# Per-tile handling of the last two FFN units: gate product, high/low split and down projection across the Activation, Vector and Tensor engines

A Trainium2 kernel in raw Bass, reviewed for correctness before it was run.

## The reference

~~~python
import numpy as np
import jax
import jax.numpy as jnp
def _softmax(x, axis=-1):
    return jax.nn.softmax(x, axis=axis)
def _gelu(x):
    return jax.nn.gelu(x, approximate=True)
def _silu(x):
    return jax.nn.silu(x)
def _sigmoid(x):
    return jax.nn.sigmoid(x)
def _layernorm(x, axis=-1, eps=1e-05):
    m = jnp.mean(x, axis=axis, keepdims=True)
    v = jnp.var(x, axis=axis, keepdims=True)
    return (x - m) / jnp.sqrt(v + eps)
def _scatter_add(tgt, idx, src, axis=0):
    return tgt.at[idx].add(src)
def _segment_sum(src, seg, n):
    return jax.ops.segment_sum(src, seg, n)
kernel_name = 'mk_xattn_ffn_d1_seqx_r8_facbec'
def setup_inputs(seed: int=0):
    np.random.seed(seed)
    _w = jnp.asarray
    def _rec_inputs():
        import jax
        import jax.numpy as jnp
        _rk = jax.random.key(seed)
        x = 0.0003765 + 1 * jax.random.normal(jax.random.fold_in(_rk, 1), (4, 256, 128), jnp.float32)
        _lenS = 256 - jax.random.randint(jax.random.fold_in(_rk, 7), (4,), 0, max(1, 256 // 4) + 1, jnp.int32)
        _lenS2 = 512 - jax.random.randint(jax.random.fold_in(_rk, 8), (4,), 0, max(1, 512 // 4) + 1, jnp.int32)
        _ctx_1024P = jax.random.normal(jax.random.fold_in(_rk, 11), (4, 16, 128), jnp.float32)
        _ctx_1024c = jax.random.dirichlet(jax.random.fold_in(_rk, 511), 0.3 * jnp.ones((16,), jnp.float32), (4, 512))
        _ctx_1024t = jnp.einsum('bsk,bkd->bsd', _ctx_1024c, _ctx_1024P)
        _ctx_1024t = _ctx_1024t * jax.lax.rsqrt(jnp.mean(jnp.square(_ctx_1024t)) + 1e-12) * 0.953939
        ctx_1024 = -0.000292821 + 1.00034 * (_ctx_1024t + 0.3 * jax.random.normal(jax.random.fold_in(_rk, 611), (4, 512, 128), jnp.float32))
        _validS = jnp.arange(256)[None, :] < _lenS[:, None]
        _validS2 = jnp.arange(512)[None, :] < _lenS2[:, None]
        _causal = jnp.tril(jnp.ones((256, 256), dtype=bool))
        mask_Bx1xSxS2_ik1 = jnp.where(jnp.broadcast_to(_validS2[:, None, None, :], (4, 1, 256, 512)), 1, 0).astype(jnp.int32)
        return (x, ctx_1024, mask_Bx1xSxS2_ik1)
    x, ctx_1024, mask_Bx1xSxS2_ik1 = _rec_inputs()
    def _L0_xattn_setup():
        import jax, jax.numpy as jnp
        import numpy as np
        HEADS = 16
        key = jax.random.key(seed)
        k1, k2, k3, k4, k5, k6 = jax.random.split(key, 6)
        N, L, E = (2, 256, 128)
        return {'values': jax.random.normal(k1, (N, L, E), dtype=jnp.float32), 'key': jax.random.normal(k2, (N, L, E), dtype=jnp.float32), 'query': jax.random.normal(k3, (N, L, E), dtype=jnp.float32), 'mask': jax.random.randint(k4, (N, 1, L, L), 0, 2, dtype=jnp.int32), 'W_out': jax.random.normal(k5, (E, E), dtype=jnp.float32) / np.sqrt(E), 'b_out': jax.random.normal(k6, (E,), dtype=jnp.float32) * 0.01}
    _L0_xattn_all = _L0_xattn_setup()
    _L0_xattn_in = {k: v for k, v in _L0_xattn_all.items() if k in ('W_out', 'b_out')}
    del _L0_xattn_all
    def _L0_ffn_setup():
        import jax, jax.numpy as jnp
        import numpy as np
        DIM = 128
        INTER = 256
        E = 8
        TOPK = 2
        ROUTE_SCALE = 1.0
        def _mlp(x, w1, w2, w3):
            h = jax.nn.silu(x @ w1.T) * (x @ w3.T)
            return h @ w2.T
        key = jax.random.key(seed)
        ks = jax.random.split(key, 10)
        s_in = 0.02
        return {'x': jax.random.normal(ks[0], (4, 256, DIM), dtype=jnp.float32), 'gate_w': jax.random.normal(ks[1], (E, DIM), dtype=jnp.float32) * s_in, 'gate_bias': jax.random.normal(ks[2], (E,), dtype=jnp.float32) * 0.01, 'w1': jax.random.normal(ks[3], (E, INTER, DIM), dtype=jnp.float32) * s_in, 'w2': jax.random.normal(ks[4], (E, DIM, INTER), dtype=jnp.float32) * s_in, 'w3': jax.random.normal(ks[5], (E, INTER, DIM), dtype=jnp.float32) * s_in, 'sw1': jax.random.normal(ks[6], (INTER, DIM), dtype=jnp.float32) * s_in, 'sw2': jax.random.normal(ks[7], (DIM, INTER), dtype=jnp.float32) * s_in, 'sw3': jax.random.normal(ks[8], (INTER, DIM), dtype=jnp.float32) * s_in}
    _L0_ffn_all = _L0_ffn_setup()
    _L0_ffn_in = {k: v for k, v in _L0_ffn_all.items() if k in ('gate_w', 'gate_bias', 'w1', 'w2', 'w3', 'sw1', 'sw2', 'sw3')}
    del _L0_ffn_all
    return {'x': x, 'ctx_1024': ctx_1024, 'mask_Bx1xSxS2_ik1': mask_Bx1xSxS2_ik1, 'L0_xattn_W_out': _L0_xattn_in['W_out'], 'L0_xattn_b_out': _L0_xattn_in['b_out'], 'L0_ffn_gate_w': _L0_ffn_in['gate_w'], 'L0_ffn_gate_bias': _L0_ffn_in['gate_bias'], 'L0_ffn_w1': _L0_ffn_in['w1'], 'L0_ffn_w2': _L0_ffn_in['w2'], 'L0_ffn_w3': _L0_ffn_in['w3'], 'L0_ffn_sw1': _L0_ffn_in['sw1'], 'L0_ffn_sw2': _L0_ffn_in['sw2'], 'L0_ffn_sw3': _L0_ffn_in['sw3']}
def reference(x, ctx_1024, mask_Bx1xSxS2_ik1, L0_xattn_W_out, L0_xattn_b_out, L0_ffn_gate_w, L0_ffn_gate_bias, L0_ffn_w1, L0_ffn_w2, L0_ffn_w3, L0_ffn_sw1, L0_ffn_sw2, L0_ffn_sw3):
    import jax
    import jax.numpy as jnp
    def _L0_xattn_ref(values, key, query, mask, W_out, b_out):
        import jax, jax.numpy as jnp
        import numpy as np
        HEADS = 16
        N, Lq, E = query.shape
        Lk = key.shape[1]
        H = HEADS
        D = E // H
        q = query.reshape(N, Lq, H, D)
        k = key.reshape(N, Lk, H, D)
        v = values.reshape(N, Lk, H, D)
        energy = jnp.einsum('nqhd,nkhd->nhqk', q, k)
        energy = jnp.where(mask == 0, jnp.float32(-1e+20), energy)
        attn = jax.nn.softmax(energy / np.float32(np.sqrt(D)), axis=3)
        out = jnp.einsum('nhqk,nkhd->nqhd', attn, v).reshape(N, Lq, H * D)
        return out @ W_out.T + b_out
    def _L0_ffn_ref(x, gate_w, gate_bias, w1, w2, w3, sw1, sw2, sw3):
        import jax, jax.numpy as jnp
        import numpy as np
        DIM = 128
        INTER = 256
        E = 8
        TOPK = 2
        ROUTE_SCALE = 1.0
        def _mlp(x, w1, w2, w3):
            h = jax.nn.silu(x @ w1.T) * (x @ w3.T)
            return h @ w2.T
        shape = x.shape
        xt = x.reshape(-1, DIM)
        T = xt.shape[0]
        logits = xt @ gate_w.T
        scores = jax.nn.softmax(logits.astype(jnp.float32), axis=-1)
        original_scores = scores
        biased = scores + gate_bias
        _, indices = jax.lax.top_k(biased, TOPK)
        weights = jnp.take_along_axis(original_scores, indices, axis=1)
        weights = (weights * ROUTE_SCALE).astype(x.dtype)
        combine = (jax.nn.one_hot(indices, E, dtype=weights.dtype) * weights[..., None]).sum(axis=1)
        y = jnp.zeros_like(xt)
        for e in range(E):
            y = y + _mlp(xt, w1[e], w2[e], w3[e]) * combine[:, e:e + 1]
        z = _mlp(xt, sw1, sw2, sw3)
        return (y + z).reshape(shape)
    x = x + _L0_xattn_ref(ctx_1024, ctx_1024, _layernorm(x, axis=-1), mask_Bx1xSxS2_ik1, L0_xattn_W_out, L0_xattn_b_out)
    x = x + _L0_ffn_ref(_layernorm(x, axis=-1), L0_ffn_gate_w, L0_ffn_gate_bias, L0_ffn_w1, L0_ffn_w2, L0_ffn_w3, L0_ffn_sw1, L0_ffn_sw2, L0_ffn_sw3)
    return x
_drawn_inputs = setup_inputs
def setup_inputs(seed=0):
    import zlib
    import numpy as np
    out = dict(_drawn_inputs(seed))
    spreads = {}
    factors = {'L0_xattn_b_out': 5.72,
     'L0_ffn_gate_w': 8.0,
     'L0_ffn_gate_bias': 8.0,
     'L0_ffn_w1': 8.0,
     'L0_ffn_w2': 8.0,
     'L0_ffn_w3': 8.0,
     'L0_ffn_sw1': 8.0,
     'L0_ffn_sw2': 8.0,
     'L0_ffn_sw3': 8.0}
    for name, (base, spread) in spreads.items():
        noise = np.random.default_rng([zlib.crc32(name.encode()), seed]).standard_normal(out[name].shape)
        drawn = base * np.exp(spread * noise) if base else spread * noise
        out[name] = jnp.asarray(drawn.astype(out[name].dtype))
    for name, factor in factors.items():
        out[name] = (out[name] * factor).astype(out[name].dtype)
    return out
~~~

## The kernel before

This version passed the check below.

Parts that the change does not touch are left out, as marked.

~~~python
from contextlib import ExitStack
import numpy as np
import concourse.bass as bass
from concourse import mybir
F32 = mybir.dt.float32
BF16 = mybir.dt.bfloat16
I32 = mybir.dt.int32
U32 = mybir.dt.uint32
F32R = mybir.dt.float32r
ALU = mybir.AluOpType
ACT = mybir.ActivationFunctionType
AX = mybir.AxisListType
P = 128
B, SQ, D, SK = 4, 256, 128, 512
HEADS, DH = 16, 8
GH = 4
GROUPS = HEADS // GH
STEPS = B * GROUPS
KT = SK // P
QT = SQ // P
TOK = B * SQ
TT = TOK // P
E, INTER, TOPK = 8, 256, 2
MT = INTER // P
HALF = 512
NHALF = TOK // HALF
HT = HALF // P
EPS = 1e-5
MASKED = -99957650920014020608.0
SCALE = 1.0 / float(np.sqrt(DH))
LOWEST = -3.0e38
MINUS_ONES = 0xBF80BF80
K_PARTS = [0, 0, 0, 1, 1, 2]
Q_PARTS = [0, 1, 2, 0, 1, 0]
SLOTS = len(K_PARTS)
SHIFT_ROW = 64
SUM_ROW = DH
C_ID, C_MEAN, C_ONE, C_LT = 0, P, 2 * P, 3 * P
C_W = 3 * P + E * E
W_SLOTS = 5
UNITS = ([(e, 0) for e in range(W_SLOTS)] + [(e, 1) for e in range(1, W_SLOTS)]
         + [(e, h) for e in range(W_SLOTS, E + 1) for h in range(NHALF)] + [(0, 1)])
LAST = len(UNITS) - 1
LAG = 2
def routed(v):
    return sum(e > 0 for e, _ in UNITS[:v])
def split_behind(v):
    e = W_SLOTS + (v - W_SLOTS - LAG) // 2
    return e if v >= W_SLOTS + LAG and (v - W_SLOTS - LAG) % 2 == 0 and e <= E else None
def slot(e):
    return 1 + (e - 1) % (W_SLOTS - 1) if e else 0
def last_unit(e):
    return max(v for v, (f, _) in enumerate(UNITS) if f == e)
def half_units(h):
    return [v for v, (_, g) in enumerate(UNITS) if g == h]
def build(nc, xT, ctxT, ctx, mask, wo, bo, gateT, gbias, ffn, cst, outT, comb):
    with ExitStack() as st:
        def sb(name, shape, dt=F32):
            return st.enter_context(nc.sbuf_tensor(name, shape, dt))
        def sem(name):
            return st.enter_context(nc.semaphore(name))
        def sems(name, n=2):
            return [sem(f"{name}{i}") for i in range(n)]
        cs = sb("cs", [P, C_W])
        ident = cs[:, C_ID:C_ID + P]
        mean_w = cs[:, C_MEAN:C_MEAN + P]
        ones = cs[:, C_ONE:C_ONE + P]
        lower = cs[:, C_LT:C_LT + E * E]
        identb = sb("identb", [P, 2, P], BF16)
        xt = sb("xt", [P, TOK])
        kT = sb("kT", [P, B, SK])
        vN = sb("vN", [P, B * KT, D])
        mask_i = sb("mask_i", [P, 2 * QT, SK], I32)
        mask_b = sb("mask_b", [P, B * QT, SK], BF16)
        wo_sb = sb("wo_sb", [P, D])
        bo_sb = sb("bo_sb", [P, 1])
        gate_sb = sb("gate_sb", [P, E])
        gb_sb = sb("gb_sb", [P, E])
        k_part = sb("k_part", [P, 3, SK], BF16)
        q_part = sb("q_part", [P, 3, SQ], BF16)
# ... lines 81 to 118 left out
        w_p += [[words[:, 3 * INTER * (2 * i + r):3 * INTER * (2 * i + r + 1)] for r in range(2)] for i in range(2)]
        g_p = [[sb(f"g_p{i}_{r}", [P, MT, HALF], F32R) for r in range(2)] for i in range(2)]
        def reuse(i):
            return prob[0][:, i].rearrange("p j q -> p (j q)")
        sil = [reuse(0), reuse(1)]
        gat = [reuse(2), reuse(3)]
        cb = [prob[1][:, i, 0:HALF // SQ].rearrange("p j q -> p (j q)") for i in range(3)]
        ps = st.enter_context(nc.psum_tensor("ps", [P, 8, 512], F32))
        MAXB, PVB, MISC = 4, 6, 7
        H3 = [2, 4]
        def H1(v):
            return 0 if v else MAXB
        YB = 6
        cst_in, x0_in, x_in, k0_in, k_in, v_in, m0_in, m_in, wo_in, gate_in = [
            sem(n) for n in "cst_in x0_in x_in k0_in k_in v_in m0_in m_in wo_in gate_in".split()]
        k_stacked, q_stacked, shift_in = sems("k_stacked"), sems("q_stacked"), sems("shift_in")
        stack_zero, ones_ok = sems("stack_zero"), sems("ones_ok")
        identb_ok, v_placed, v_zero, mask_ok = sem("identb_ok"), sem("v_placed"), sem("v_zero"), sem("mask_ok")
        kp_chain, kp_ok, qp_chain, qp_ok = sem("kp_chain"), sem("kp_ok"), sem("qp_chain"), sem("qp_ok")
        max_scored, max_taken = sem("max_scored"), sem("max_taken")
        sp_chain, sp_ok, srow_ok = sem("sp_chain"), sem("sp_ok"), sem("srow_ok")
        scored, exp_ok = sem("scored"), sem("exp_ok")
        pv_ok, pv_copied, pvt_ok, rsum_ok, on_ok = sem("pv_ok"), sem("pv_copied"), sem("pvt_ok"), sem("rsum_ok"), sem("on_ok")
        misc_written, oT_ok, x1_ok = sem("misc_written"), sem("oT_ok"), sem("x1_ok")
        dif_ok, sq_ok, var_ok = sems("dif_ok"), sems("sq_ok"), sems("var_ok")
        rstd_ok, diag_ok, norm_ok = sems("rstd_ok"), sems("diag_ok"), sems("norm_ok")
        xh_ok, xl_ok = sem("xh_ok"), sem("xl_ok")
        lg_ok, r_chain, ex_in, ex_ok, cw_ok, cwT_ok = (
            sem("lg_ok"), sem("r_chain"), sem("ex_in"), sem("ex_ok"), sem("cw_ok"), sem("cwT_ok"))
        comb_out = sem("comb_out")
        cb_in = sems("cb_in", 3)
        w_in = sems("w_in")
        wh_ok, wl_ok = sem("wh_ok"), sem("wl_ok")
        h1_ok, h3_ok, sil_ok, scaled_ok = sem("h1_ok"), sem("h3_ok"), sem("sil_ok"), sem("scaled_ok")
        gat_ok, gh_ok, gl0_ok, gl_ok, y_ok, ot_ok, out_done = (
            sem("gat_ok"), sem("gh_ok"), sem("gl0_ok"), sem("gl_ok"), sem("y_ok"), sem("ot_ok"), sem("out_done"))
        def low_ready(v):
            return (gl_ok, v) if v else (gl0_ok, 1)
        def misc_ops(n, u, place):
            b, g = divmod(n, GROUPS)
            at = (g, u, place)
            ops = []
            if (u, place) == (1, "a") and n + 1 < STEPS:
                ops.append(("shift", n + 1))
            if (n, u, place) == (0, 0, "b"):
                ops.append(("bc1", 1))
            if b + 2 < B:
                ops += {(3, 0, "b"): [("mean1", b + 2)], (3, 2, "a"): [("var1", b + 2)],
                        (3, 3, "b"): [("bc1", b + 2)]}.get(at, [])
            if b:
                ops += {(1, 0, "a"): [("oT", b - 1)], (1, 0, "b"): [("wout", b - 1)], (1, 2, "a"): [("mean2", b - 1)],
                        (1, 3, "a"): [("var2", b - 1)], (2, 0, "b"): [("bc2", b - 1)],
                        (2, 2, "a"): [("gate", b - 1)]}.get(at, [])
            if (n, u, place) == CWT0:
                ops.append(("cwT", 0))
            return ops
        ROUTE0 = (GROUPS * 3 + 2, 0)
        CWT0 = (GROUPS * 3 + 3, 0, "b")
        VALUES_AT = {0: (0, 1), 1: (2, 3)}
        TURN_AT = 3
        SPLIT_AT = [(4, 1), (5, 0), (9, 0), (13, 0), (14, 1)]
        misc_all = [("mean1", 0), ("var1", 0), ("bc1", 0), ("mean1", 1), ("shift", 0), ("var1", 1)]
        for n in range(STEPS):
            for u in range(KT):
                misc_all += misc_ops(n, u, "a") + misc_ops(n, u, "b")
        misc_all += [(w, B - 1) for w in ("oT", "wout", "mean2", "var2", "bc2", "gate")] + [("cwT", 1)]
        misc_at = {op: i for i, op in enumerate(misc_all)}
        block = st.enter_context(nc.Block())
        @block.sync
        def _(sp):
# ... lines 189 to 191 left out
            def stack(b):
                i = b % 2
                if b >= 2:
                    sp.wait_ge(scored, KT * GROUPS * (b - 1))
                else:
                    sp.wait_ge(stack_zero[i], 2)
                sp.wait_ge(kp_ok, b + 1)
# ... lines 199 to 219 left out
            def load_cb(v):
                e, h = UNITS[v]
                k = routed(v)
                if k >= 3:
                    sp.wait_ge(scaled_ok, k - 2)
                sp.dma_start(cb[k % 3], comb[e - 1:e, HALF * h:HALF * (h + 1)].broadcast_to([P, HALF])
                             ).then_inc(cb_in[k % 3], 16)
            def store_comb(h):
                sp.wait_ge(cwT_ok, h + 1)
                sp.dma_start(comb[:, HALF * h:HALF * (h + 1)].rearrange("e (t p) -> e t p", p=P), cwT[:]
                             ).then_inc(comb_out, 16)
                sp.wait_ge(comb_out, 16 * (h + 1))
# ... lines 232 to 238 left out
            store_comb(1)
            for v in range(W_SLOTS, LAST):
                load_cb(v)
                if split_behind(v) and split_behind(v) < E:
                    load_w(split_behind(v) + 1)
            for h in range(NHALF):
                sp.wait_ge(ot_ok, h + 1)
                sp.dma_start(outT[:, h * HALF:(h + 1) * HALF], x1[:, h * HALF:(h + 1) * HALF]).then_inc(out_done, 16)
            sp.wait_ge(out_done, 16 * NHALF)
        @block.scalar
        def _(act):
# ... lines 250 to 266 left out
            def shift_row(n):
                b, g = divmod(n, GROUPS)
                act.wait_ge(misc_written, misc_at["shift", n] + 1)
                if n >= 2:
                    act.wait_ge(shift_in[n % 2], 16 * (n // 2))
                nc.scalar.copy(s_row[:, n % 2, :], ps[0:3 * GH, MISC, 0:SQ // 2].bitcast(BF16)).then_inc(srow_ok, 1)
                act.wait_ge(srow_ok, n + 1)
                if g == 0 and b >= 2:
# ... lines 275 to 281 left out
            def pv_copy(n):
                act.wait_ge(pv_ok, n + 1)
                if n:
                    act.wait_ge(pvt_ok, n)
                nc.scalar.copy(pv_sb[:], ps[:, PVB, 0:SQ]).then_inc(pv_copied, 1)
            def oT_copy(b):
                act.wait_ge(misc_written, misc_at["oT", b] + 1)
                nc.scalar.copy(oT[:], ps[:, MISC, 0:SQ]).then_inc(oT_ok, 1)
            def cwT_copy(h):
                act.wait_ge(misc_written, misc_at["cwT", h] + 1)
                if h:
                    act.wait_ge(comb_out, 16 * h)
                nc.scalar.copy(cwT[:], ps[0:E * HT, MISC, 0:P]).then_inc(cwT_ok, 1)
            def route_exp(h):
                act.wait_ge(ex_in, h + 1)
                nc.scalar.activation(ex[:], ex[:], ACT.Exp).then_inc(ex_ok, 1)
            def x_high(b):
                act.wait_ge(norm_ok[1], b + 1)
                c = slice(SQ * b, SQ * (b + 1))
                nc.scalar.copy(xn2_p[0][:, c], xn2[:, c]).then_inc(xh_ok, 1)
            def w_high(e):
                act.wait_ge(w_in[e % 2], 16 * (e // 2 + 1))
                if e == 3:
                    act.wait_ge(scored, KT * GROUPS * (B - 1))
                if e >= W_SLOTS:
                    act.wait_ge(y_ok, last_unit(e - W_SLOTS + 1) + 1)
                nc.scalar.copy(w_p[slot(e)][0], w_raw[e % 2][:]).then_inc(wh_ok, 1)
            def misc_use(what, i):
                if what == "shift":
# ... lines 311 to 321 left out
            for n in range(STEPS):
                for u in range(KT):
# ... lines 324 to 327 left out
                    nc.scalar.activation(prob[n % 2][:, u].rearrange("p j q -> p (j q)"),
                                         ps[:, bank:bank + 2, :].rearrange("p a q -> p (a q)"),
                                         ACT.Exp, scale=SCALE).then_inc(exp_ok, 1)
                    for op in misc_ops(n, u, "a"):
# ... lines 332 to 340 left out
            def silu(v):
                act.wait_ge(h1_ok, v + 1)
                if v >= 2:
                    act.wait_ge(gat_ok, v - 1)
                nc.scalar.activation(sil[v % 2], ps[:, H1(v):H1(v) + MT, :].rearrange("p m t -> p (m t)"),
                                     ACT.Silu).then_inc(sil_ok, 1)
            def gate_high(v):
                act.wait_ge(gat_ok, v + 1)
                if v >= 2:
                    act.wait_ge(y_ok, v - 1)
                nc.scalar.copy(g_p[v % 2][0][:].rearrange("p m t -> p (m t)"), gat[v % 2]).then_inc(gh_ok, 1)
            pv_copy(STEPS - 1)
            silu(0)
            oT_copy(B - 1)
            silu(1)
            square(1, B - 1)
            gate_high(0)
            gate_high(1)
            silu(2)
            x_high(B - 1)
            route_exp(1)
            silu(3)
            gate_high(2)
            silu(4)
            gate_high(3)
            cwT_copy(1)
            for v in range(5, LAST):
                silu(v)
                gate_high(v - 1)
                if split_behind(v):
                    w_high(split_behind(v))
            act.wait_ge(gat_ok, LAST - 1)
            for m in range(MT):
                act.wait_ge(h1_ok, LAST + m + 1)
                nc.scalar.activation(sil[LAST % 2][:, HALF * m:HALF * (m + 1)], ps[:, m, :], ACT.Silu).then_inc(sil_ok, 1)
                if m == 0:
                    gate_high(LAST - 1)
            act.wait_ge(y_ok, LAST - 1)
            for m in range(MT):
                act.wait_ge(gat_ok, LAST + m + 1)
                nc.scalar.copy(g_p[LAST % 2][0][:, m, :], gat[LAST % 2][:, HALF * m:HALF * (m + 1)]).then_inc(gh_ok, 1)
        @block.gpsimd
        def _(pool):
            G = nc.gpsimd
            G.memset(mhalf[:], -0.5).then_inc(v_zero, 1)
            G.memset(k_st[0][:].bitcast(U32), 0).then_inc(stack_zero[0], 1)
            pool.wait_ge(stack_zero[0], 2)
            G.memset(k_st[0][SHIFT_ROW:SHIFT_ROW + 3, :, :].bitcast(U32), MINUS_ONES).then_inc(ones_ok[0], 1)
            pool.wait_ge(ones_ok[0], 1)
            pool.wait_ge(v_zero, 1)
            def power(i, b):
                pool.wait_ge(var_ok[i], b + 1)
                G.tensor_tensor(rstd[i][:], vareps[i][:], mhalf[:], ALU.pow).then_inc(rstd_ok[i], 1)
            def split_q(b):
                pool.wait_ge(norm_ok[0], b + 1)
                pool.wait_ge(q_stacked[(b - 1) % 2], 16 * SLOTS * ((b - 1) // 2 + 1))
                G.tensor_copy(q_part[:, 0, :], qn[:]).then_inc(qp_chain, 1)
                pool.wait_ge(qp_chain, 3 * b + 1)
                G.tensor_tensor(q_rest[:], qn[:], q_part[:, 0, :], ALU.subtract).then_inc(qp_chain, 1)
                pool.wait_ge(qp_chain, 3 * b + 2)
                G.tensor_copy(q_part[:, 1, :], q_rest[:]).then_inc(qp_chain, 1)
                pool.wait_ge(qp_chain, 3 * b + 3)
                G.tensor_tensor(q_part[:, 2, :], q_rest[:], q_part[:, 1, :], ALU.subtract).then_inc(qp_ok, 1)
            def split_k(b):
                pool.wait_ge(k_stacked[(b - 1) % 2], 16 * SLOTS * ((b - 1) // 2 + 1))
                G.tensor_copy(k_part[:, 0, :], kT[:, b, :]).then_inc(kp_chain, 1)
                pool.wait_ge(kp_chain, 3 * b + 1)
                G.tensor_tensor(k_rest[:], kT[:, b, :], k_part[:, 0, :], ALU.subtract).then_inc(kp_chain, 1)
                pool.wait_ge(kp_chain, 3 * b + 2)
                G.tensor_copy(k_part[:, 1, :], k_rest[:]).then_inc(kp_chain, 1)
                pool.wait_ge(kp_chain, 3 * b + 3)
                G.tensor_tensor(k_part[:, 2, :], k_rest[:], k_part[:, 1, :], ALU.subtract).then_inc(kp_ok, 1)
            def shift_parts(n):
                i = n % 2
# ... lines 415 to 418 left out
                pool.wait_ge(sp_chain, 3 * n + 1)
                G.tensor_tensor(s_rest[:], rmax[:, i], s_part[:, i, :, 0, :], ALU.subtract).then_inc(sp_chain, 1)
                pool.wait_ge(sp_chain, 3 * n + 2)
                G.tensor_copy(s_part[:, i, :, 1, :], s_rest[:]).then_inc(sp_chain, 1)
                pool.wait_ge(sp_chain, 3 * n + 3)
                G.tensor_tensor(s_part[:, i, :, 2, :], s_rest[:], s_part[:, i, :, 1, :],
                                ALU.subtract).then_inc(sp_ok, 1)
            def place_v(n):
                b, g = divmod(n, GROUPS)
# ... lines 428 to 433 left out
            def split_x(b):
                pool.wait_ge(norm_ok[1], b + 1)
                c = slice(SQ * b, SQ * (b + 1))
                G.tensor_copy(xn2_p[0][:, c], xn2[:, c]).then_inc(xh_ok, 1)
                pool.wait_ge(xh_ok, b + 1)
                G.tensor_tensor(xn2_p[1][:, c], xn2[:, c], xn2_p[0][:, c].bitcast(F32), ALU.subtract).then_inc(xl_ok, 1)
            def w_low(e):
                pool.wait_ge(wh_ok, e + 1)
                i = slot(e)
                G.tensor_tensor(w_p[i][1], w_raw[e % 2][:], w_p[i][0].bitcast(F32), ALU.subtract).then_inc(wl_ok, 1)
            power(0, 0)
            G.memset(v_st[:], 0.0).then_inc(v_zero, 1)
# ... lines 446 to 481 left out
            def scale(v):
                k = routed(v)
                pool.wait_ge(cb_in[k % 3], 16 * (k // 3 + 1))
                pool.wait_ge(sil_ok, v + 1)
                s = sil[v % 2].rearrange("p (m t) -> p m t", m=MT)
                G.tensor_tensor(s, s, cb[k % 3].unsqueeze(1).broadcast_to([P, MT, HALF]), ALU.mult
                                ).then_inc(scaled_ok, 1)
            scale(1)
            power(1, B - 1)
            pool.wait_ge(gh_ok, 1)
            G.tensor_tensor(g_p[0][1][:].rearrange("p m t -> p (m t)"), gat[0],
                            g_p[0][0][:].bitcast(F32).rearrange("p m t -> p (m t)"), ALU.subtract).then_inc(gl0_ok, 1)
            scale(2)
            scale(3)
# ... lines 496 to 501 left out
        def _(dve):
            V = nc.vector
            def norm_dif(i, b):
# ... lines 505 to 508 left out
                V.tensor_tensor(dif[i][:], src[:, SQ * b:SQ * (b + 1)], ps[:, MISC, 0:SQ],
                                ALU.subtract).then_inc(dif_ok[i], 1)
            def norm_var(i, b):
                dve.wait_ge(misc_written, misc_at[f"var{i + 1}", b] + 1)
                V.tensor_scalar(vareps[i][:], ps[:, MISC, 0:QT], EPS, None, ALU.add).then_inc(var_ok[i], 1)
            def norm_diag(i, b):
                dve.wait_ge(rstd_ok[i], b + 1)
# ... lines 516 to 518 left out
            def norm_out(i, b):
# ... lines 520 to 522 left out
                out = (qn[:], xn2[:, SQ * b:SQ * (b + 1)])[i]
                V.tensor_tensor(out, dif[i][:], ps[:, MISC, 0:SQ], ALU.mult).then_inc(norm_ok[i], 1)
            def masks(b):
                dve.wait_ge((m0_in, m_in)[b % 2], 16 * (b // 2 + 1))
                i = b % 2
                V.tensor_scalar(mask_b[:, QT * b:QT * (b + 1), :], mask_i[:, QT * i:QT * (i + 1), :], 0.0, MASKED,
                                ALU.is_equal, ALU.mult).then_inc(mask_ok, 1)
            def row_max(n, j, tiles=range(QT)):
                b = n // GROUPS
                if n >= 2 and j == 0 and tiles[0] == 0:
# ... lines 533 to 538 left out
            def normalize(n):
# ... lines 540 to 546 left out
                V.tensor_tensor(o_nat[:, :, GH * g:GH * (g + 1), :], o[:, :, :, 0:DH],
                                rsum[:].unsqueeze(3).broadcast_to([P, QT, GH, DH]), ALU.mult).then_inc(on_ok, 1)
            def residual(b):
                dve.wait_ge(misc_written, misc_at["wout", b] + 1)
# ... lines 551 to 554 left out
            def gate_copy(b):
                dve.wait_ge(misc_written, misc_at["gate", b] + 1)
                V.tensor_copy(lg[:, QT * b:QT * (b + 1), :],
                              ps[:, MISC, 0:QT * E].rearrange("p (t e) -> p t e", e=E)).then_inc(lg_ok, 1)
            def misc_use(what, i):
                if what in ("mean1", "mean2"):
# ... lines 561 to 569 left out
            def split(part, rest, src, chain, done, before=0):
                V.tensor_copy(part[:, 0, :], src).then_inc(chain, 1)
                dve.wait_ge(chain, before + 1)
                V.tensor_tensor(rest[:], src, part[:, 0, :], ALU.subtract).then_inc(chain, 1)
                dve.wait_ge(chain, before + 2)
                V.tensor_copy(part[:, 1, :], rest[:]).then_inc(chain, 1)
                dve.wait_ge(chain, before + 3)
                V.tensor_tensor(part[:, 2, :], rest[:], part[:, 1, :], ALU.subtract).then_inc(done, 1)
            steps = [0]
            def link(ins):
# ... lines 580 to 582 left out
            def route_scores(h):
                dve.wait_ge(lg_ok, 2 * (h + 1))
                l = lg[:, HT * h:HT * (h + 1), :]
                link(V.tensor_reduce(r1[:], l, AX.X, ALU.max))
                V.tensor_tensor(ex[:], l, r1[:].unsqueeze(2).broadcast_to([P, HT, E]), ALU.subtract).then_inc(ex_in, 1)
            def route_weights(h):
                dve.wait_ge(ex_ok, h + 1)
# ... lines 590 to 600 left out
                link(V.tensor_tensor(eqm[:], eqm[:], lower.rearrange("p (a b) -> p a b", a=E).unsqueeze(1)
                                     .broadcast_to([P, HT, E, E]), ALU.mult))
                link(V.tensor_tensor(gtm[:], gtm[:], eqm[:], ALU.add))
                link(V.tensor_reduce(rank[:], gtm[:], AX.X, ALU.add))
                if h:
                    dve.wait_ge(misc_written, misc_at["cwT", h - 1] + 1)
                V.scalar_tensor_tensor(out=cw[:].rearrange("p e t -> p t e"), in0=rank[:], scalar=float(TOPK),
                                       in1=scr[:], op0=ALU.is_lt, op1=ALU.mult).then_inc(cw_ok, 1)
            for i in range(2):
                V.memset(q_st[i][:].bitcast(U32), 0).then_inc(stack_zero[i], 1)
# ... lines 611 to 614 left out
            dve.wait_ge(kp_chain, 1)
            V.tensor_tensor(k_rest[:], kT[:, 0, :], k_part[:, 0, :], ALU.subtract).then_inc(kp_chain, 1)
            norm_var(0, 0)
            dve.wait_ge(kp_chain, 2)
            V.tensor_copy(k_part[:, 1, :], k_rest[:]).then_inc(kp_chain, 1)
            dve.wait_ge(kp_chain, 3)
            V.tensor_tensor(k_part[:, 2, :], k_rest[:], k_part[:, 1, :], ALU.subtract).then_inc(kp_ok, 1)
            norm_diag(0, 0)
            V.tensor_copy(identb[:, 0, :], ident).then_inc(identb_ok, 1)
# ... lines 624 to 666 left out
            normalize(STEPS - 1)
            def gate_unit(v):
                dve.wait_ge(h3_ok, v + 1)
                if UNITS[v][0]:
                    dve.wait_ge(scaled_ok, routed(v + 1))
                else:
                    dve.wait_ge(sil_ok, v + 1)
                if v >= 2:
                    dve.wait_ge(*low_ready(v - 2))
                bank = H3[v % 2]
                V.tensor_tensor(gat[v % 2], sil[v % 2], ps[:, bank:bank + MT, :].rearrange("p m t -> p (m t)"),
                                ALU.mult).then_inc(gat_ok, 1)
            def gate_low(v):
                dve.wait_ge(gh_ok, v + 1)
                V.tensor_tensor(g_p[v % 2][1][:].rearrange("p m t -> p (m t)"), gat[v % 2],
                                g_p[v % 2][0][:].bitcast(F32).rearrange("p m t -> p (m t)"),
                                ALU.subtract).then_inc(gl_ok, 1)
            residual(B - 1)
            norm_dif(1, B - 1)
            gate_unit(0)
            norm_var(1, B - 1)
            gate_unit(1)
            norm_diag(1, B - 1)
            norm_out(1, B - 1)
            gate_low(1)
            c = slice(SQ * (B - 1), SQ * B)
            dve.wait_ge(xh_ok, B)
            V.tensor_tensor(xn2_p[1][:, c], xn2[:, c], xn2_p[0][:, c].bitcast(F32), ALU.subtract).then_inc(xl_ok, 1)
            gate_copy(B - 1)
            route_scores(1)
            gate_unit(2)
            route_weights(1)
            gate_low(2)
            gate_unit(3)
            gate_low(3)
            for v in range(4, LAST - 1):
                gate_unit(v)
                gate_low(v)
            gate_unit(LAST - 1)
            gate_low(LAST - 1)
            tiles = [slice(HALF * m, HALF * (m + 1)) for m in range(MT)]
            dve.wait_ge(h3_ok, LAST + 1)
            for m in range(MT):
                dve.wait_ge(sil_ok, LAST + m + 1)
                V.tensor_tensor(gat[LAST % 2][:, tiles[m]], sil[LAST % 2][:, tiles[m]], ps[:, H3[LAST % 2] + m, :],
                                ALU.mult).then_inc(gat_ok, 1)
            for m in range(MT):
                dve.wait_ge(gh_ok, LAST + m + 1)
                V.tensor_tensor(g_p[LAST % 2][1][:, m, :], gat[LAST % 2][:, tiles[m]],
                                g_p[LAST % 2][0][:, m, :].bitcast(F32), ALU.subtract).then_inc(gl_ok, 1)
            for h in range(NHALF):
                dve.wait_ge(y_ok, half_units(h)[-1] + 1)
                V.tensor_tensor(x1[:, h * HALF:(h + 1) * HALF], ps[:, YB + h, :], x1[:, h * HALF:(h + 1) * HALF],
                                ALU.add).then_inc(ot_ok, 1)
        @block.tensor
        def _(pe):
            T = nc.tensor
            READ = {"mean1": dif_ok[0], "mean2": dif_ok[1], "var1": var_ok[0], "var2": var_ok[1], "bc1": norm_ok[0],
                    "bc2": norm_ok[1], "shift": srow_ok, "wout": x1_ok, "gate": lg_ok, "oT": oT_ok, "cwT": cwT_ok}
            def misc_free(k):
                if k:
                    what, i = misc_all[k - 1]
                    pe.wait_ge(READ[what], i + 1)
            def misc_op(what, i):
                misc_free(misc_at[what, i])
                out = ps[:, MISC, :]
                if what in ("mean1", "mean2"):
                    src = xt if what == "mean1" else x1
                    if what == "mean1":
                        pe.wait_ge(*((x_in, 16) if i else (x0_in, 16)))
                    else:
                        pe.wait_ge(x1_ok, i + 1)
                    ins = T.matmul(out[:, 0:SQ], mean_w, src[:, SQ * i:SQ * (i + 1)], start=True, stop=True)
                if what in ("var1", "var2"):
                    z = int(what[-1]) - 1
                    pe.wait_ge(sq_ok[z], i + 1)
                    for t in range(QT):
                        ins = T.matmul(out[:, t:t + 1], sq[z][:, P * t:P * (t + 1)], mean_w[:, 0:1], start=True, stop=True)
                if what in ("bc1", "bc2"):
                    z = int(what[-1]) - 1
# ... lines 747 to 772 left out
                ins.then_inc(misc_written, 1)
            def max_scores(n, j, tiles=range(QT)):
                b, g = divmod(n, GROUPS)
                if g == 0 and j == 0 and tiles[0] == 0:
                    pe.wait_ge(ones_ok[b % 2], 1)
                    pe.wait_ge(k_stacked[b % 2], 16 * SLOTS * (b // 2 + 1))
                    pe.wait_ge(q_stacked[b % 2], 16 * SLOTS * (b // 2 + 1))
                h = GH * g + j
                for t in tiles:
                    r = QT * (GH * n + j) + t
                    if r >= QT:
                        pe.wait_ge(max_taken, r - QT + 1)
                    T.matmul(ps[:, MAXB + t, :], q_st[b % 2][:, h, P * t:P * (t + 1)], k_st[b % 2][:, h, :],
                             start=True, stop=True).then_inc(max_scored, 1)
            def scores(n, u):
# ... lines 788 to 792 left out
                for a in range(2):
                    out = ps[:, 2 * (u % 2) + a, :]
                    for c in range(2):
                        h = GH * g + 2 * a + c
# ... lines 797 to 802 left out
                ins.then_inc(scored, 1)
            def values(n, tiles):
                pe.wait_ge(exp_ok, KT * n + tiles[-1] + 1)
                if tiles[0] == 0:
                    pe.wait_ge(v_placed, n + 1)
                    if n:
                        pe.wait_ge(on_ok, n)
                for u in tiles:
                    for j in range(GH):
                        ins = T.matmul(ps[32 * j:32 * j + 32, PVB, 0:SQ], v_st[:, n % GROUPS, u, j, :],
                                       prob[n % 2][:, u, j, :], start=(u == 0), stop=(u == KT - 1),
                                       skip_group_check=True)
                if tiles[-1] == KT - 1:
                    ins.then_inc(pv_ok, 1)
            def transpose_out(n):
                pe.wait_ge(pv_copied, n + 1)
                for t in range(QT):
                    ins = T.transpose(ps[:, PVB, SQ + P * t:SQ + P * (t + 1)], pv_sb[:, P * t:P * (t + 1)], ident)
                ins.then_inc(pvt_ok, 1)
            def three(bank, lhs, rhs, start=True, stop=True):
                for k, (a, b) in enumerate([(0, 0), (0, 1), (1, 0)]):
                    ins = T.matmul(ps[:, bank, :], lhs[a], rhs[b], start=start and k == 0, stop=stop and k == 2,
                                   skip_group_check=True)
                return ins
            def w_part(v, first):
                w = w_p[slot(UNITS[v][0])]
                return [w[r][:, first:first + P] for r in range(2)]
            def h1(v, tiles=range(MT)):
                e, h = UNITS[v]
                pe.wait_ge(wl_ok, e + 1)
# ... lines 833 to 835 left out
                if v > 1:
                    pe.wait_ge(sil_ok, v)
                x = [xn2_p[r][:, HALF * h:HALF * (h + 1)] for r in range(2)]
                for m in tiles:
                    ins = three(H1(v) + m, w_part(v, P * m), x)
                    if m == MT - 1 or v == LAST:
                        ins.then_inc(h1_ok, 1)
            pe.wait_ge(cst_in, 16)
# ... lines 844 to 857 left out
            for n in range(STEPS):
                for u in range(KT):
                    if (n, u) == (STEPS - 1, 0):
                        pe.wait_ge(max_taken, QT * GH * STEPS)
                        h1(0)
                    if n + 2 < STEPS:
                        max_scores(n + 2, u, [0])
                    scores(n, u)
                    for op in misc_ops(n, u, "a"):
                        misc_op(*op)
                    if n + 2 < STEPS:
                        max_scores(n + 2, u, [1])
                    if u == TURN_AT and n:
                        transpose_out(n - 1)
                    if u in VALUES_AT and n:
                        values(n - 1, VALUES_AT[u])
                    for op in misc_ops(n, u, "b"):
                        misc_op(*op)
            def h3(v, tiles=range(MT)):
                h = UNITS[v][1]
                if v >= 2:
                    pe.wait_ge(gat_ok, v - 1)
                elif v == 1:
                    pe.wait_ge(sil_ok, 1)
                else:
                    pe.wait_ge(exp_ok, KT * STEPS)
                x = [xn2_p[r][:, HALF * h:HALF * (h + 1)] for r in range(2)]
                for m in tiles:
                    ins = three(H3[v % 2] + m, w_part(v, INTER + P * m), x)
                if tiles[-1] == MT - 1:
                    ins.then_inc(h3_ok, 1)
            def down(v):
                h = UNITS[v][1]
                for m in range(MT):
                    if v < LAST:
                        pe.wait_ge(*low_ready(v))
                    else:
                        pe.wait_ge(gl_ok, v + m)
                    ins = three(YB + h, w_part(v, 2 * INTER + P * m), [g_p[v % 2][r][:, m, :] for r in range(2)],
                                start=(v == half_units(h)[0] and m == 0), stop=(v == half_units(h)[-1] and m == MT - 1))
                ins.then_inc(y_ok, 1)
            last = B - 1
            values(STEPS - 1, range(KT - 1))
            values(STEPS - 1, [KT - 1])
            h1(1, [0])
            transpose_out(STEPS - 1)
            h1(1, [1])
            misc_op("oT", last)
            h3(0, [0])
            misc_op("wout", last)
            h3(0, [1])
            misc_op("mean2", last)
            h3(1)
            misc_op("var2", last)
            h1(2)
            misc_op("bc2", last)
            h3(2)
            misc_op("gate", last)
            pe.wait_ge(on_ok, STEPS)
            down(0)
            h1(3)
            down(1)
            h3(3)
            h1(4)
            h3(4)
            down(2)
            misc_op("cwT", 1)
            misc_free(len(misc_all))
# ... lines 926 to 928 left out
            for v in range(6, len(UNITS) + LAG):
                if v < LAST:
                    h1(v)
                    h3(v)
                if v == LAST:
                    h3(v)
                    h1(v)
                down(v - LAG)
def kernel(**inputs):
# ... lines 938 to 941 left out
    def up(w, sw):
        return np.concatenate([sw[None], w]).transpose(0, 2, 1)[:, order]
    def down(w, sw):
        w = np.concatenate([sw[None], w])[:, order].transpose(0, 2, 1)
        return w.reshape(E + 1, MT, P, D).transpose(0, 2, 1, 3).reshape(E + 1, P, MT * D)
    ffn = np.concatenate([up(a["L0_ffn_w1"], a["L0_ffn_sw1"]), up(a["L0_ffn_w3"], a["L0_ffn_sw3"]),
                          down(a["L0_ffn_w2"], a["L0_ffn_sw2"])], axis=2)
# ... lines 949 to 961 left out
    args = [nc.dram_tensor(k, v.shape, mybir.dt.from_np(v.dtype), kind="ExternalInput").ap() for k, v in arrays.items()]
    out = nc.dram_tensor("out_0_dram", (P, TOK), F32, kind="ExternalOutput").ap()
    comb = nc.dram_tensor("comb_dram", (E, TOK), F32, kind="Internal").ap()
# ... lines 965 to 968 left out
    y[:, order] = got.T
    return y.reshape(B, SQ, D)
~~~

## The change

The change shortens the tail of the FFN pipeline. The last two units, from `CUT = LAST - 1` on, are now gated, split into high and low parts and fed to the down projection one 512-column tile at a time, where only the last unit was handled that way before. A helper `gated(v, m)` gives the count that `gat_ok` and `gh_ok` reach at each tile, and `low_ready(v, m)` derives the `gl_ok` count from it. The Activation engine also copies both tiles of unit `CUT` before the last unit's Silu.

~~~diff
--- before.py
+++ after.py
@@ -40,14 +40,17 @@
 W_SLOTS = 5
 UNITS = ([(e, 0) for e in range(W_SLOTS)] + [(e, 1) for e in range(1, W_SLOTS)]
          + [(e, h) for e in range(W_SLOTS, E + 1) for h in range(NHALF)] + [(0, 1)])
 LAST = len(UNITS) - 1
+CUT = LAST - 1
 LAG = 2
 def routed(v):
     return sum(e > 0 for e, _ in UNITS[:v])
 def split_behind(v):
     e = W_SLOTS + (v - W_SLOTS - LAG) // 2
     return e if v >= W_SLOTS + LAG and (v - W_SLOTS - LAG) % 2 == 0 and e <= E else None
+def gated(v, m=MT - 1):
+    return v + 1 if v < CUT else CUT + MT * (v - CUT) + m + 1
 def slot(e):
     return 1 + (e - 1) % (W_SLOTS - 1) if e else 0
 def last_unit(e):
     return max(v for v, (f, _) in enumerate(UNITS) if f == e)
@@ -151,10 +154,10 @@
         wh_ok, wl_ok = sem("wh_ok"), sem("wl_ok")
         h1_ok, h3_ok, sil_ok, scaled_ok = sem("h1_ok"), sem("h3_ok"), sem("sil_ok"), sem("scaled_ok")
         gat_ok, gh_ok, gl0_ok, gl_ok, y_ok, ot_ok, out_done = (
             sem("gat_ok"), sem("gh_ok"), sem("gl0_ok"), sem("gl_ok"), sem("y_ok"), sem("ot_ok"), sem("out_done"))
-        def low_ready(v):
-            return (gl_ok, v) if v else (gl0_ok, 1)
+        def low_ready(v, m=MT - 1):
+            return (gl_ok, gated(v, m) - 1) if v else (gl0_ok, 1)
         def misc_ops(n, u, place):
             b, g = divmod(n, GROUPS)
             at = (g, u, place)
             ops = []
@@ -368,18 +371,20 @@
                 silu(v)
                 gate_high(v - 1)
                 if split_behind(v):
                     w_high(split_behind(v))
-            act.wait_ge(gat_ok, LAST - 1)
+            def gate_high_tile(v, m):
+                act.wait_ge(gat_ok, gated(v, m))
+                if m == 0:
+                    act.wait_ge(y_ok, v - 1)
+                nc.scalar.copy(g_p[v % 2][0][:, m, :], gat[v % 2][:, HALF * m:HALF * (m + 1)]).then_inc(gh_ok, 1)
+            for m in range(MT):
+                gate_high_tile(CUT, m)
             for m in range(MT):
                 act.wait_ge(h1_ok, LAST + m + 1)
                 nc.scalar.activation(sil[LAST % 2][:, HALF * m:HALF * (m + 1)], ps[:, m, :], ACT.Silu).then_inc(sil_ok, 1)
-                if m == 0:
-                    gate_high(LAST - 1)
-            act.wait_ge(y_ok, LAST - 1)
             for m in range(MT):
-                act.wait_ge(gat_ok, LAST + m + 1)
-                nc.scalar.copy(g_p[LAST % 2][0][:, m, :], gat[LAST % 2][:, HALF * m:HALF * (m + 1)]).then_inc(gh_ok, 1)
+                gate_high_tile(LAST, m)
         @block.gpsimd
         def _(pool):
             G = nc.gpsimd
             G.memset(mhalf[:], -0.5).then_inc(v_zero, 1)
@@ -698,23 +703,26 @@
             route_weights(1)
             gate_low(2)
             gate_unit(3)
             gate_low(3)
-            for v in range(4, LAST - 1):
+            for v in range(4, CUT):
                 gate_unit(v)
                 gate_low(v)
-            gate_unit(LAST - 1)
-            gate_low(LAST - 1)
-            tiles = [slice(HALF * m, HALF * (m + 1)) for m in range(MT)]
-            dve.wait_ge(h3_ok, LAST + 1)
-            for m in range(MT):
-                dve.wait_ge(sil_ok, LAST + m + 1)
-                V.tensor_tensor(gat[LAST % 2][:, tiles[m]], sil[LAST % 2][:, tiles[m]], ps[:, H3[LAST % 2] + m, :],
-                                ALU.mult).then_inc(gat_ok, 1)
-            for m in range(MT):
-                dve.wait_ge(gh_ok, LAST + m + 1)
-                V.tensor_tensor(g_p[LAST % 2][1][:, m, :], gat[LAST % 2][:, tiles[m]],
-                                g_p[LAST % 2][0][:, m, :].bitcast(F32), ALU.subtract).then_inc(gl_ok, 1)
+            for v in range(CUT, LAST + 1):
+                tiles = [slice(HALF * m, HALF * (m + 1)) for m in range(MT)]
+                dve.wait_ge(h3_ok, v + 1)
+                dve.wait_ge(*low_ready(v - 2))
+                for m in range(MT):
+                    if v == LAST:
+                        dve.wait_ge(sil_ok, LAST + m + 1)
+                    else:
+                        dve.wait_ge(scaled_ok, routed(v + 1))
+                    V.tensor_tensor(gat[v % 2][:, tiles[m]], sil[v % 2][:, tiles[m]], ps[:, H3[v % 2] + m, :],
+                                    ALU.mult).then_inc(gat_ok, 1)
+                for m in range(MT):
+                    dve.wait_ge(gh_ok, gated(v, m))
+                    V.tensor_tensor(g_p[v % 2][1][:, m, :], gat[v % 2][:, tiles[m]],
+                                    g_p[v % 2][0][:, m, :].bitcast(F32), ALU.subtract).then_inc(gl_ok, 1)
             for h in range(NHALF):
                 dve.wait_ge(y_ok, half_units(h)[-1] + 1)
                 V.tensor_tensor(x1[:, h * HALF:(h + 1) * HALF], ps[:, YB + h, :], x1[:, h * HALF:(h + 1) * HALF],
                                 ALU.add).then_inc(ot_ok, 1)
@@ -888,12 +896,9 @@
                     ins.then_inc(h3_ok, 1)
             def down(v):
                 h = UNITS[v][1]
                 for m in range(MT):
-                    if v < LAST:
-                        pe.wait_ge(*low_ready(v))
-                    else:
-                        pe.wait_ge(gl_ok, v + m)
+                    pe.wait_ge(*low_ready(v, m))
                     ins = three(YB + h, w_part(v, 2 * INTER + P * m), [g_p[v % 2][r][:, m, :] for r in range(2)],
                                 start=(v == half_units(h)[0] and m == 0), stop=(v == half_units(h)[-1] and m == MT - 1))
                 ins.then_inc(y_ok, 1)
             last = B - 1
~~~

## The check

The check is the build for the chip, then a run in the instruction-level simulator with its race detector on. The run must end, and the outputs must be finite and agree with the reference within bounds. The ways it can end:

A. it passes
B. a data race: two accesses to the same memory (SBUF, PSUM or DRAM) that nothing orders, a PSUM bank conflict among them
C. a semaphore race: a wait that different increments can meet, or an increment or clear that is not ordered with a wait and can change what the wait sees
D. deadlock or hang: instructions wait on each other for ever, whether the build finds the cycle, the simulator stops, or the run times out
E. NaN or inf turns up in an output or on the way
F. wrong values: finite, but they differ from the reference by more than the check allows
G. a read of memory that was never written or still holds another tile's data, or an access out of bounds
H. the build refuses the kernel: no space, an operand or instruction that the hardware rules do not allow, or a check of the builder such as low-precision accumulation
I. the chip stops the program with an error

## The review, before the run

**Constants.** `UNITS` holds 5 + 4 + 8 + 1 = 18 entries, so `LAST` = 17 and `CUT` = 16. Unit 16 is (8, 1), routed. Unit 17 is (0, 1), shared. `gated` gives v + 1 up to unit 15, then 17 and 18 for unit 16, and 19 and 20 for unit 17.

**`gat_ok`.** The Vector engine increments once per unit for 0 to 15, then twice per unit, giving 16, 17, 18, 19, 20. This matches `gated`.
- Old-style waits that remain are `silu(v)` with `v - 1` ≤ 15, `gate_high(v)` with at most 16 (the loop ends at `gate_high(15)`), and `h3(v)` with `v - 1` ≤ 16.
- All of these refer to units up to 15, where one unit is still one count.

**`gh_ok`.** `gate_high` runs for 0 to 15, giving 16. `gate_high_tile` then adds 17 to 20. The Vector waits `gated(v, m)` match tile by tile.

**`gl_ok`.** Unit 0 reports on `gl0_ok`, so units 1 to 15 give 15. The tiles then give 16, 17, 18, 19. `low_ready(16, m)` is 16 and 17, and `low_ready(17, m)` is 18 and 19. `down(v)` waits for exactly the tile it reads. For v < `CUT` the value is v, as before.

**Removed wait.** `act.wait_ge(gat_ok, LAST - 1)` protected `sil[1]`, which unit 15's product reads, from the last Silu. The Activation engine now passes `gate_high_tile(CUT, 0)` first, which waits for `gat_ok` ≥ 17. That is stronger than the required 16.

**`gat` reuse.** `dve.wait_ge(*low_ready(v - 2))` gives `gl_ok` ≥ 14 and ≥ 15. Those counts follow the low pass of units 14 and 15, which itself waited on `gh_ok`. Both earlier readers are therefore done.

**`g_p` reuse.** At m = 0 the Activation engine waits for `y_ok` ≥ `v - 1`, which is 15 or 16, so `down(14)` or `down(15)` has finished. Tile 1 follows on the same engine. The Vector write of the low part follows through `gh_ok`.

**`sil` and scale.** Unit 16 waits for `scaled_ok` ≥ `routed(17)` = 16, which is the count after `scale(16)`. Unit 17 waits for `sil_ok` 18 and 19. Whole-unit Silus give 17 and the two tiles give 18 and 19.

**PSUM.** Unit 16's product reads banks 2 and 3. `h3(17)` writes banks 4 and 5 after `gat_ok` ≥ 16, when unit 15 has been read. `h1(17)` writes banks 0 and 1 after `sil_ok` ≥ 17, when `silu(16)` has read them. `down` accumulates in banks 6 and 7, and its start and stop flags are unchanged. The final add reads bank 6 at `y_ok` ≥ 16 and bank 7 at ≥ 18.

**Deadlock.** This deserves the least trust, because the Activation engine now blocks on unit 16's tiles before the last Silu.
- `gat_ok` 17 and 18 need `h3(16)`, `scale(16)` and `gl_ok` ≥ 14.
- `scale(16)` needs `silu(16)`, which the Activation engine issued earlier.
- `h3(16)` needs `gat_ok` ≥ 15. `y_ok` 15 needs `down(14)`, which needs `gl_ok` 14.
- None of these depends on the last Silu.
- The Tensor engine then runs `h3(17)`, `h1(17)` and `down(15)` on `gat_ok` 16, `sil_ok` 17 and `gl_ok` 15.
- `gate_high_tile(17, 0)` needs `y_ok` 16, which is `down(15)`. `down(16)` and `down(17)` come last. No cycle exists.

**Semaphore ordering.** In the changed region each of `gat_ok`, `gh_ok`, `gl_ok` and `sil_ok` has a single incrementing engine working in order. No wait can be met by a foreign increment.

**Same-engine read after write.** The low pass reads `gat` tile m after `gh_ok` ≥ `gated(v, m)`. That count follows the Activation wait on `gat_ok` at the same value, so a semaphore orders the pair, as the Trainium skill's VectorE page requires.

**Shapes and numerics.** The tile slices and `ps[:, H3[v % 2] + m, :]` are the forms the previous version used for unit 17. F32R outputs and the F32 bitcast are the same. The arithmetic is only cut into tiles, so values are unchanged. Every tile m of both units is written before it is read.

**Omitted lines.** The rest of the Pool loop and three lines of `h1` are not shown. The change does not touch them, and counts below unit 16 are as before.

Chances: A 95%, B 1%, C 1%, D 1.5%, E 0.2%, F 0.5%, G 0.3%, H 0.4%, I 0.1%.

Forecast: A

## The result

The version passed the check.

## Which parts matter

Each of these was run through the same check:

- the change without its part at lines 376 to 381 (from `if m == 0:`) of the kernel before: failed with a data race ("RaceCondition: Single-core race (core 0) / WRITE(g_p0_0) without proper synchronization with prior op WRITE(g_p0_0) which is Activation instruction #182, but this WRITE is only synchronized with Activation instructions through #181. / Prior Instruction I-619 : ACT TensorCopy wait:S[y_ok]>=15 out=[dt.float32r@g_p0_0_set:[[1024, 128], [1, 512]]] in=[dt.float32@prob0_set+2048:[[4096, 128], [1, 512]]]  update:S[gh_ok]++1")
- the change without its part at lines 702 to 895 (from `for v in range(4, LAST - 1):`) of the kernel before: deadlocked ("DeadlockException: Deadlock detected! / simulate(): machine quiescent with 38 timeline(s) still parked — deadlock: /   core 0 I-1584: parked on SemWait { wait: SyncWait { sync_type: semaphore, id: 173, ant_name: Some("sil_ok"), wait_mode: sem_ge_imm, wait_value: Some(18), wait_reg: None }, receive_overhead_ns: 7 }")

## Why

The change holds because three things move together: the order of the Activation engine's code, the number of increments per unit, and the waits on the counts past unit 15.

**Order on the Activation engine, and the counts that free it.** Both copies `gate_high_tile(CUT, m)` stand before the Silu of unit 17. Their waits are `gat_ok` ≥ 17 and ≥ 18, since `gated(16, 0)` = 17 and `gated(16, 1)` = 18. The Vector engine reaches both with unit 16 alone, because its new loop increments `gat_ok` once per tile. Those products need `h3(16)`, `scaled_ok` ≥ 16 and `gl_ok` ≥ 14, and none of these depends on the Silu of unit 17.

The second run shows this dependence by keeping the old Vector and Tensor code under the new Activation code.
- Vector code order is `gate_unit(LAST - 1)`, which brings `gat_ok` to 17, then `gate_low(LAST - 1)`, then `dve.wait_ge(sil_ok, LAST + m + 1)`, which is 18 for m = 0. The product that brings `gat_ok` to 18 comes after that wait.
- Activation code order is tile 0 of unit 16 (`gat_ok` ≥ 17), then tile 1 (`gat_ok` ≥ 18), then the Silu that brings `sil_ok` to 18.
- The Vector engine therefore waits for the Activation engine's Silu, and the Activation engine waits for the Vector engine's product. The message names a wait on `sil_ok` of 18. In the code shown only the Vector engine has that wait. The Activation engine's side follows from the code; the message as printed does not show it.

**One writer per tile of `g_p`.** Unit 16 uses `g_p[0][0]`, and the new code writes each tile of it once. In the first run the old `gate_high(LAST - 1)` stayed behind the two tile copies, so the whole buffer was written again. That call waits for `gat_ok` ≥ 17 and `y_ok` ≥ 15, and neither follows the copy of tile 0. The detector reported two unordered writes of `g_p0_0`. The prior one waits for `y_ok` ≥ 15, writes 512 columns from the start and reads `prob0_set+2048`, which is `gat[0]`. That is `gate_high_tile(16, 0)`. Program order on one engine did not count as ordering for these two writes.

In the full change, unit 17 writes `g_p[1][0]` after `act.wait_ge(y_ok, v - 1)`, which is 16. That count means `down(15)` has read the buffer, and `down(15)` itself waited for `gl_ok` ≥ 15.

**Per-tile waits in `down`.** `low_ready(v, m)` is `gated(v, m) - 1`, because unit 0 reports on `gl0_ok`. The waits are 16, 17, 18 and 19, and `gl_ok` ends at 19. Without the `- 1` the last wait would be 20 and would never be met (not run).

**Waits left in the old form.** `h3(17)` still waits for `gat_ok` ≥ `v - 1` = 16. That count means all of unit 15 only because unit 15 lies below `CUT`. With `CUT = LAST - 2`, 16 would mark only its first tile, and bank 5 could be overwritten before its read (not run).

**Not settled.** The second run put back the Vector and Tensor parts together, so it does not test the new `down` waits alone. The first run also put back the old copies of unit 17, which wait for `gat_ok` of 18 and 19 instead of 19 and 20; the printed message does not concern them. No run leaves out `dve.wait_ge(*low_ready(v - 2))` alone. The previous version passed without that wait for unit 17, so its necessity is open. Nothing shown measures a gain in time.

## On a chip

No chip run is shown, so status and timing on hardware are open. The Trainium skill's PSUM page says that two engines on the same bank and quadrant at once raise an error and can corrupt data. By the code, the Vector reads of banks 2 to 5 and the Activation reads of banks 0 and 1 are separated from the Tensor writes by `gat_ok`, `h3_ok`, `h1_ok` and `sil_ok`, but only the simulator has confirmed it.

## The review in hindsight

The forecast was right. The deciding step was to count `gat_ok` past unit 15 and then to check that what releases 17 and 18 does not need the last Silu: "None of these depends on the last Silu." The review called the Activation engine's new blocking point the place of least trust. The run with the old Vector and Tensor code hung on that exchange, with `sil_ok` stuck below 18.

The `g_p` paragraph named the `y_ok` wait that orders reuse across units. It did not state that the old `gate_high(LAST - 1)` had to go once the tile copies existed; the first run shows that a second write of the same unit's buffer, with no wait that follows the first, is reported as a race even from the same engine. This is an omission of emphasis, since the diff removes that call.

The check of the remaining old-style waits was also sound. It covered `silu`, `gate_high` and `h3` and found that all refer to units up to 15, where one unit is still one count.

## What to carry to other kernels

When a stage is cut so that one unit gives several increments, list every wait on that semaphore on every engine and recompute its number, including the waits left in the old form. If the consumer's copies also move ahead of another producer step in the same engine, check that the counts they wait for can be reached without that step; old counts under the new order deadlocked here. When tile writes replace a whole-buffer write, remove the old write, because the race detector reported two writes from one engine with no semaphore that orders them.
